# Filler matmuls on TensorE around the start of the second layer's stacked scores, and the semaphore they wait on

A Trainium2 kernel in raw Bass, reviewed for correctness before it was run.

## The reference

~~~python
import numpy as np
import jax
import jax.numpy as jnp
def _softmax(x, axis=-1):
    return jax.nn.softmax(x, axis=axis)
def _gelu(x):
    return jax.nn.gelu(x, approximate=True)
def _silu(x):
    return jax.nn.silu(x)
def _sigmoid(x):
    return jax.nn.sigmoid(x)
def _layernorm(x, axis=-1, eps=1e-05):
    m = jnp.mean(x, axis=axis, keepdims=True)
    v = jnp.var(x, axis=axis, keepdims=True)
    return (x - m) / jnp.sqrt(v + eps)
def _scatter_add(tgt, idx, src, axis=0):
    return tgt.at[idx].add(src)
def _segment_sum(src, seg, n):
    return jax.ops.segment_sum(src, seg, n)
kernel_name = 'mk_adaln_d2_jaxref_r8_28c836'
def setup_inputs(seed: int=0):
    np.random.seed(seed)
    _w = jnp.asarray
    def _L0_attn_setup():
        import jax, jax.numpy as jnp
        import numpy as np
        B, T, C = (2, 256, 128)
        NHEADS = 16
        HEAD_DIM = C // NHEADS
        THETA = 10000.0
        SCALE_BASE = 512.0
        GN_EPS = 1e-05
        def _rotate_half(x):
            x1 = x[..., 0::2]
            x2 = x[..., 1::2]
            return jnp.stack([-x2, x1], axis=-1).reshape(x.shape)
        def _rope_xpos(q, k, T):
            d = q.shape[-1]
            half = jnp.arange(0, d, 2, dtype=jnp.float32)
            inv_freq = 1.0 / THETA ** (half / d)
            t = jnp.arange(T, dtype=jnp.float32)
            freqs = t[:, None] * inv_freq[None, :]
            freqs = jnp.repeat(freqs, 2, axis=-1)
            scale_vec = (half + 0.4 * d) / (1.4 * d)
            power = (t - T // 2) / SCALE_BASE
            scale = scale_vec[None, :] ** power[:, None]
            scale = jnp.repeat(scale, 2, axis=-1)
            cos, sin = (jnp.cos(freqs), jnp.sin(freqs))
            q = q * (cos * scale) + _rotate_half(q) * (sin * scale)
            k = k * (cos / scale) + _rotate_half(k) * (sin / scale)
            return (q, k)
        def _decay_mask(T):
            gamma = 1.0 - 2.0 ** (-5.0 - jnp.arange(NHEADS, dtype=jnp.float32))
            idx = jnp.arange(T)
            diff = idx[:, None] - idx[None, :]
            causal = diff >= 0
            expn = jnp.where(causal, diff, 0).astype(jnp.float32)
            return jnp.where(causal[None], gamma[:, None, None] ** expn[None], 0.0)
        key = jax.random.key(seed)
        ks = jax.random.split(key, 4)
        s = 0.02
        return {'x': jax.random.normal(ks[0], (B, T, C), jnp.float32), 'w_qkv': jax.random.normal(ks[1], (3 * C, C), jnp.float32) * s, 'w_gated': jax.random.normal(ks[2], (C, C), jnp.float32) * s, 'w_proj': jax.random.normal(ks[3], (C, C), jnp.float32) * s, 'gn_weight': jnp.ones((C,), jnp.float32), 'gn_bias': jnp.zeros((C,), jnp.float32)}
    _L0_attn_in = _L0_attn_setup()
    def _L0_ffn_setup():
        import jax, jax.numpy as jnp
        import numpy as np
        D_MODEL, D_FF, N_EXPERTS, TOP_K = (128, 512, 8, 2)
        key = jax.random.key(seed)
        k0, k1, k2, k3 = jax.random.split(key, 4)
        x = jax.random.normal(k0, (2, 256, D_MODEL), dtype=jnp.float32)
        Wg = jax.random.normal(k1, (D_MODEL, N_EXPERTS), dtype=jnp.float32) * 0.02
        W1 = jax.random.normal(k2, (N_EXPERTS, D_MODEL, D_FF), dtype=jnp.float32) * 0.02
        b1 = jnp.zeros((N_EXPERTS, D_FF), dtype=jnp.float32)
        W2 = jax.random.normal(k3, (N_EXPERTS, D_FF, D_MODEL), dtype=jnp.float32) * 0.02
        b2 = jnp.zeros((N_EXPERTS, D_MODEL), dtype=jnp.float32)
        return {'x': x, 'Wg': Wg, 'W1': W1, 'b1': b1, 'W2': W2, 'b2': b2}
    _L0_ffn_in = _L0_ffn_setup()
    _L0_c = _w((lambda *s: np.random.randn(*s).astype(np.float32) * 0.05)(8, 128))
    _L0_wmod = _w((lambda *s: np.random.randn(*s).astype(np.float32) * 0.05)(128, 6 * 128) * 128 ** (-0.5))
    def _L1_attn_setup():
        import jax, jax.numpy as jnp
        import numpy as np
        D_MODEL = 128
        NUM_HEADS = 16
        HEAD_DIM = D_MODEL // NUM_HEADS
        CHUNK = 256
        BATCH = 1
        SEQ = 1024
        key = jax.random.key(seed)
        ks = jax.random.split(key, 5)
        hidden_states = jax.random.normal(ks[0], (BATCH, SEQ, D_MODEL), dtype=jnp.float32)
        scale = 0.02
        Wq = jax.random.normal(ks[1], (D_MODEL, D_MODEL), dtype=jnp.float32) * scale
        Wk = jax.random.normal(ks[2], (D_MODEL, D_MODEL), dtype=jnp.float32) * scale
        Wv = jax.random.normal(ks[3], (D_MODEL, D_MODEL), dtype=jnp.float32) * scale
        Wo = jax.random.normal(ks[4], (D_MODEL, D_MODEL), dtype=jnp.float32) * scale
        return {'hidden_states': hidden_states, 'Wq': Wq, 'Wk': Wk, 'Wv': Wv, 'Wo': Wo}
    _L1_attn_in = _L1_attn_setup()
    def _L1_ffn_setup():
        import jax, jax.numpy as jnp
        import numpy as np
        TOP_K = 2
        NUM_EXPERTS = 8
        B, T, H, F = (4, 256, 128, 512)
        key = jax.random.key(seed)
        ks = jax.random.split(key, 6)
        s_in = 1.0 / np.sqrt(H)
        s_ff = 1.0 / np.sqrt(F)
        return {'x': jax.random.normal(ks[0], (B, T, H), dtype=jnp.float32), 'router_w': jax.random.normal(ks[1], (NUM_EXPERTS, H), dtype=jnp.float32) * s_in, 'router_b': jax.random.normal(ks[2], (NUM_EXPERTS,), dtype=jnp.float32) * 0.01, 'gate_w': jax.random.normal(ks[3], (NUM_EXPERTS, F, H), dtype=jnp.float32) * s_in, 'up_w': jax.random.normal(ks[4], (NUM_EXPERTS, F, H), dtype=jnp.float32) * s_in, 'down_w': jax.random.normal(ks[5], (NUM_EXPERTS, H, F), dtype=jnp.float32) * s_ff}
    _L1_ffn_in = _L1_ffn_setup()
    _L1_c = _w((lambda *s: np.random.randn(*s).astype(np.float32) * 0.05)(8, 128))
    _L1_wmod = _w((lambda *s: np.random.randn(*s).astype(np.float32) * 0.05)(128, 6 * 128) * 128 ** (-0.5))
    _d = {'L0_attn_x': _L0_attn_in['x'], 'L0_attn_w_qkv': _L0_attn_in['w_qkv'], 'L0_attn_w_gated': _L0_attn_in['w_gated'], 'L0_attn_w_proj': _L0_attn_in['w_proj'], 'L0_attn_gn_weight': _L0_attn_in['gn_weight'], 'L0_attn_gn_bias': _L0_attn_in['gn_bias'], 'L0_ffn_Wg': _L0_ffn_in['Wg'], 'L0_ffn_W1': _L0_ffn_in['W1'], 'L0_ffn_b1': _L0_ffn_in['b1'], 'L0_ffn_W2': _L0_ffn_in['W2'], 'L0_ffn_b2': _L0_ffn_in['b2'], 'L0_c': _L0_c, 'L0_wmod': _L0_wmod, 'L1_attn_Wq': _L1_attn_in['Wq'], 'L1_attn_Wk': _L1_attn_in['Wk'], 'L1_attn_Wv': _L1_attn_in['Wv'], 'L1_attn_Wo': _L1_attn_in['Wo'], 'L1_ffn_router_w': _L1_ffn_in['router_w'], 'L1_ffn_router_b': _L1_ffn_in['router_b'], 'L1_ffn_gate_w': _L1_ffn_in['gate_w'], 'L1_ffn_up_w': _L1_ffn_in['up_w'], 'L1_ffn_down_w': _L1_ffn_in['down_w'], 'L1_c': _L1_c, 'L1_wmod': _L1_wmod}
    _x0 = _d['L0_attn_x']
    _d['L0_attn_x'] = jax.random.normal(jax.random.fold_in(jax.random.key(seed), 1), (8, 256, 128), dtype=_x0.dtype)
    del _x0
    return _d
def reference(L0_attn_x, L0_attn_w_qkv, L0_attn_w_gated, L0_attn_w_proj, L0_attn_gn_weight, L0_attn_gn_bias, L0_ffn_Wg, L0_ffn_W1, L0_ffn_b1, L0_ffn_W2, L0_ffn_b2, L0_c, L0_wmod, L1_attn_Wq, L1_attn_Wk, L1_attn_Wv, L1_attn_Wo, L1_ffn_router_w, L1_ffn_router_b, L1_ffn_gate_w, L1_ffn_up_w, L1_ffn_down_w, L1_c, L1_wmod):
    def _L0_attn_ref(x, w_qkv, w_gated, w_proj, gn_weight, gn_bias):
        import jax, jax.numpy as jnp
        import numpy as np
        B, T, C = (2, 256, 128)
        NHEADS = 16
        HEAD_DIM = C // NHEADS
        THETA = 10000.0
        SCALE_BASE = 512.0
        GN_EPS = 1e-05
        def _rotate_half(x):
            x1 = x[..., 0::2]
            x2 = x[..., 1::2]
            return jnp.stack([-x2, x1], axis=-1).reshape(x.shape)
        def _rope_xpos(q, k, T):
            d = q.shape[-1]
            half = jnp.arange(0, d, 2, dtype=jnp.float32)
            inv_freq = 1.0 / THETA ** (half / d)
            t = jnp.arange(T, dtype=jnp.float32)
            freqs = t[:, None] * inv_freq[None, :]
            freqs = jnp.repeat(freqs, 2, axis=-1)
            scale_vec = (half + 0.4 * d) / (1.4 * d)
            power = (t - T // 2) / SCALE_BASE
            scale = scale_vec[None, :] ** power[:, None]
            scale = jnp.repeat(scale, 2, axis=-1)
            cos, sin = (jnp.cos(freqs), jnp.sin(freqs))
            q = q * (cos * scale) + _rotate_half(q) * (sin * scale)
            k = k * (cos / scale) + _rotate_half(k) * (sin / scale)
            return (q, k)
        def _decay_mask(T):
            gamma = 1.0 - 2.0 ** (-5.0 - jnp.arange(NHEADS, dtype=jnp.float32))
            idx = jnp.arange(T)
            diff = idx[:, None] - idx[None, :]
            causal = diff >= 0
            expn = jnp.where(causal, diff, 0).astype(jnp.float32)
            return jnp.where(causal[None], gamma[:, None, None] ** expn[None], 0.0)
        Bx, Tx, Cx = x.shape
        qkv = x @ w_qkv.T
        q, k, v = jnp.split(qkv, 3, axis=-1)
        def to_heads(u):
            return u.reshape(Bx, Tx, NHEADS, HEAD_DIM).transpose(0, 2, 1, 3)
        q, k, v = (to_heads(q), to_heads(k), to_heads(v))
        q, k = _rope_xpos(q, k, Tx)
        mask = _decay_mask(Tx)
        scores = jnp.einsum('bhtd,bhsd->bhts', q, k) * HEAD_DIM ** (-0.5)
        scores = scores * mask[None]
        y = jnp.einsum('bhts,bhsd->bhtd', scores, v)
        y = y.transpose(0, 2, 1, 3).reshape(Bx, Tx, Cx)
        yt = y.transpose(0, 2, 1).reshape(Bx, NHEADS, HEAD_DIM, Tx)
        mean = yt.mean(axis=(2, 3), keepdims=True)
        var = yt.var(axis=(2, 3), keepdims=True)
        yn = (yt - mean) / jnp.sqrt(var + GN_EPS)
        yn = yn.reshape(Bx, Cx, Tx)
        yn = yn * gn_weight[None, :, None] + gn_bias[None, :, None]
        yn = yn.transpose(0, 2, 1)
        out = jax.nn.silu(x @ w_gated.T) * yn
        return out @ w_proj.T
    def _L0_ffn_ref(x, Wg, W1, b1, W2, b2):
        import jax, jax.numpy as jnp
        import numpy as np
        D_MODEL, D_FF, N_EXPERTS, TOP_K = (128, 512, 8, 2)
        B = x.shape[:-1]
        xs = x.reshape(-1, x.shape[-1])
        T = xs.shape[0]
        gate_logits = xs @ Wg
        weights, sel = jax.lax.top_k(gate_logits, TOP_K)
        weights = jax.nn.softmax(weights.astype(jnp.float32), axis=1).astype(x.dtype)
        h = jax.nn.relu(jnp.einsum('td,edf->etf', xs, W1) + b1[:, None, :])
        out_e = jnp.einsum('etf,efd->etd', h, W2) + b2[:, None, :]
        tok = jnp.arange(T)
        picked = out_e[sel, tok[:, None]]
        out = jnp.einsum('tk,tkd->td', weights, picked)
        return out.reshape(*B, x.shape[-1])
    def _L1_attn_ref(hidden_states, Wq, Wk, Wv, Wo):
        import jax, jax.numpy as jnp
        import numpy as np
        D_MODEL = 128
        NUM_HEADS = 16
        HEAD_DIM = D_MODEL // NUM_HEADS
        CHUNK = 256
        BATCH = 1
        SEQ = 1024
        B, S, D = hidden_states.shape
        H, hd, C = (NUM_HEADS, HEAD_DIM, CHUNK)
        Nc = S // C
        def split_heads(x):
            return x.reshape(B, S, H, hd).transpose(0, 2, 1, 3).reshape(B, H, Nc, C, hd)
        q = split_heads(hidden_states @ Wq.T)
        k = split_heads(hidden_states @ Wk.T)
        v = split_heads(hidden_states @ Wv.T)
        scores = jnp.einsum('bhnqd,bhnkd->bhnqk', q, k) / np.sqrt(hd).astype(jnp.float32)
        causal = jnp.tril(jnp.ones((C, C), dtype=bool))
        scores = jnp.where(causal, scores, -jnp.inf)
        attn = jax.nn.softmax(scores, axis=-1)
        out = jnp.einsum('bhnqk,bhnkd->bhnqd', attn, v)
        out = out.reshape(B, H, S, hd).transpose(0, 2, 1, 3).reshape(B, S, D)
        return out @ Wo.T
    def _L1_ffn_ref(x, router_w, router_b, gate_w, up_w, down_w):
        import jax, jax.numpy as jnp
        import numpy as np
        TOP_K = 2
        NUM_EXPERTS = 8
        B, T, H, F = (4, 256, 128, 512)
        logits = jnp.einsum('bth,eh->bte', x, router_w) + router_b
        topv, topi = jax.lax.top_k(logits, TOP_K)
        gates = jax.nn.softmax(topv, axis=-1)
        def body(acc, inputs):
            e, gw, uw, dw = inputs
            w = jnp.sum(gates * (topi == e), axis=-1)
            h = jax.nn.silu(jnp.einsum('bth,fh->btf', x, gw)) * jnp.einsum('bth,fh->btf', x, uw)
            y = jnp.einsum('btf,hf->bth', h, dw)
            return (acc + y * w[..., None], None)
        init = jnp.zeros_like(x)
        xs = (jnp.arange(NUM_EXPERTS), gate_w, up_w, down_w)
        out, _ = jax.lax.scan(body, init, xs)
        return out
    x = L0_attn_x
    mod = (_silu(L0_c) @ L0_wmod).reshape(L0_c.shape[0], 6, 1, -1)
    sa, ca, ga, sb, cb, gb = (mod[:, 0], mod[:, 1], mod[:, 2], mod[:, 3], mod[:, 4], mod[:, 5])
    ga = (2 * (ga >= 0) - 1) * jnp.maximum(jnp.abs(ga), 0.25)
    gb = (2 * (gb >= 0) - 1) * jnp.maximum(jnp.abs(gb), 0.25)
    h = _layernorm(x, axis=-1) * (1 + ca) + sa
    x = x + ga * _L0_attn_ref(h, L0_attn_w_qkv, L0_attn_w_gated, L0_attn_w_proj, L0_attn_gn_weight, L0_attn_gn_bias)
    h = _layernorm(x, axis=-1) * (1 + cb) + sb
    x = x + gb * _L0_ffn_ref(h, L0_ffn_Wg, L0_ffn_W1, L0_ffn_b1, L0_ffn_W2, L0_ffn_b2)
    mod = (_silu(L1_c) @ L1_wmod).reshape(L1_c.shape[0], 6, 1, -1)
    sa, ca, ga, sb, cb, gb = (mod[:, 0], mod[:, 1], mod[:, 2], mod[:, 3], mod[:, 4], mod[:, 5])
    ga = (2 * (ga >= 0) - 1) * jnp.maximum(jnp.abs(ga), 0.25)
    gb = (2 * (gb >= 0) - 1) * jnp.maximum(jnp.abs(gb), 0.25)
    h = _layernorm(x, axis=-1) * (1 + ca) + sa
    x = x + ga * _L1_attn_ref(h, L1_attn_Wq, L1_attn_Wk, L1_attn_Wv, L1_attn_Wo)
    h = _layernorm(x, axis=-1) * (1 + cb) + sb
    x = x + gb * _L1_ffn_ref(h, L1_ffn_router_w, L1_ffn_router_b, L1_ffn_gate_w, L1_ffn_up_w, L1_ffn_down_w)
    return x
_drawn_inputs = setup_inputs
def setup_inputs(seed=0):
    import zlib
    import numpy as np
    out = dict(_drawn_inputs(seed))
    spreads = {'L0_attn_gn_weight': (1.0, 0.6),
     'L0_attn_gn_bias': (0.0, 0.8),
     'L0_ffn_b1': (0.0, 0.8),
     'L0_ffn_b2': (0.0, 0.388)}
    factors = {'L0_attn_w_qkv': 6.275,
     'L0_attn_w_gated': 6.124,
     'L0_attn_w_proj': 5.859,
     'L0_ffn_W1': 4.225,
     'L0_ffn_W2': 3.42,
     'L1_attn_Wq': 8.0,
     'L1_attn_Wk': 8.0,
     'L1_attn_Wv': 8.0,
     'L1_attn_Wo': 8.0,
     'L1_ffn_router_b': 27.988}
    for name, (base, spread) in spreads.items():
        noise = np.random.default_rng([zlib.crc32(name.encode()), seed]).standard_normal(out[name].shape)
        drawn = base * np.exp(spread * noise) if base else spread * noise
        out[name] = jnp.asarray(drawn.astype(out[name].dtype))
    for name, factor in factors.items():
        out[name] = (out[name] * factor).astype(out[name].dtype)
    return out
~~~

## The kernel before

This version failed with a semaphore race:

~~~text
SemaphoreRace: PE (I-1983) waits for semaphore $128 stacked1_0 >= 16, which can be met by SP (I-119) (incremented it to 16) and also by SP (I-123) (incremented it to 80): on hardware the wait may pass after either.
~~~

Parts that the change does not touch are left out, as marked.

~~~python
from contextlib import ExitStack
from itertools import zip_longest
import numpy as np
import concourse.bass as bass
from concourse import mybir
F32 = mybir.dt.float32
BF16 = mybir.dt.bfloat16
I32 = mybir.dt.int32
U32 = mybir.dt.uint32
ALU = mybir.AluOpType
ACT = mybir.ActivationFunctionType
AX_X = mybir.AxisListType.X
P = 128
NB, T, C = 8, 256, 128
H, HD = 16, 8
E, F = 8, 512
TOK = NB * T
NT = TOK // P
KT = T // P
FK = F // P
CHOICES = 2
TILES = (CHOICES * TOK + E * (P - 1)) // P
RING = 4
EPS = 1e-5
FLOOR = 0.25
BIG = 3.0e38
PARTS = 3
HALF_ROWS = 64
MAX_ROW = 48
HH = H // 2
SLOTS = 12
MAX_LATE = 4
LAST_LOADS = 4
LANES = 4
STACKS = 4
TWO_ONES = float(np.array([0x3F803F80], np.uint32).view(np.float32)[0])
CONST_COLS = [("ident", P), ("causal", P), ("same_head", P),
# ... lines 38 to 43 left out
CONST_N = _o
D_MAJOR = np.arange(C).reshape(H, HD).T.reshape(-1)
def shape_constants():
# ... lines 47 to 52 left out
    d, h = p % HD, p // HD
    half = np.arange(0, HD, 2)
    inv_freq = 1.0 / 10000.0 ** (half / HD)
    t = np.arange(T)
    angle = t[None, :] * inv_freq[d // 2][:, None]
    scale = ((half + 0.4 * HD) / (1.4 * HD))[d // 2][:, None] ** ((t - T // 2) / 512.0)[None, :]
    gamma = (1.0 - 2.0 ** (-5.0 - h))[:, None]
    q_side = scale * gamma ** (t - P)[None, :] * HD ** -0.5
# ... lines 61 to 119 left out
def adaln_layers(nc, ins, out):
    ctx = ExitStack()
    with ctx:
        def sb(name, shape, dt=F32):
            return ctx.enter_context(nc.sbuf_tensor(name, [P] + shape, dt))
        def dram(name, shape, dt=F32):
            return nc.dram_tensor(name, shape, dt, kind="Internal").ap()
        handle = Named(lambda name: ctx.enter_context(nc.semaphore(name)))
# ... lines 128 to 130 left out
        X = sb("X", [NT, C])
# ... lines 132 to 169 left out
        V = sb("V", [2, KT, 8 * 48])
# ... lines 171 to 263 left out
        bank = [ctx.enter_context(nc.psum_tensor(f"bank{i}", [P, 512], F32)) for i in range(4)]
        pair = [ctx.enter_context(nc.psum_tensor(f"pair{i}", [P, 1024], F32)) for i in range(2)]
        P0, P1, P2, Y0 = bank
        HIDDEN = P1[:, :], P2[:, :]
        UP = Y0[:, :], pair[0][:, 0:512]
        Y_ROWS = pair[0][:, 512:512 + C], pair[1][:, 0:C]
# ... lines 270 to 286 left out
        LAG = {0: dict(scores=1, back=2, route=3, last=4, logits=4), 1: dict(max_rows=2, mods=3, back=4, logits=5, last=5)}
# ... lines 288 to 293 left out
        EXP_LEAD = SLOTS * LAG[1]["mods"]
        MAX_LEAD = SLOTS + MAX_LATE
        STEPS = {l: range(-1, NB + LAG[l]["last"]) for l in range(2)}
# ... lines 297 to 422 left out
        def _(pe):
# ... lines 424 to 443 left out
                    i = pe.matmul(P1[:, side * T:(side + 1) * T], w_qks[:, side * C:(side + 1) * C], h_t[:, b % 2],
                                  start=True, stop=True)
                i.then_inc(sem["qks_ps"], 1)
            def project_v(l, b, ps):
                for k in range(KT):
                    i = pe.matmul(ps[:, k * P:(k + 1) * P], h_t[:, b % 2, k * P:(k + 1) * P], w_v[:, :],
                                  start=True, stop=True)
                if l == 0:
                    i = pe.matmul(ps[:, T:2 * T], w_gate[:, :], h_t[:, b % 2], start=True, stop=True)
                i.then_inc(sem[f"v_ps{l}"], 1)
            def retention_scores(b, g):
                if g == 0:
                    pe.wait_ge(sem["q_heads"], b + 1)
                at_least(pe, sem["masked"], 4 * b + g - 1)
                ch = g // 2
                for n in range(2):
                    rows = slice(32 * (2 * (g % 2) + n), 32 * (2 * (g % 2) + n + 1))
                    i = pe.matmul(pair[g % 2][:, n * 512:(n + 1) * 512].rearrange("p (j t) -> p j t", j=4),
                                  qk[rows, b % 3, T + ch * P:T + (ch + 1) * P], q_heads[b % 2][rows, :, ch * P:(ch + 1) * P],
                                  start=True, stop=True)
                i.then_inc(sem["scores0"], 1)
            def retention_pv(b, g):
                pe.wait_ge(sem["masked"], 4 * b + g + 1)
                ch = g // 2
                if g == 0:
                    pe.wait_ge(sem["v_0"], b + 1)
                    at_least(pe, sem["y_kept"], b)
                for j in range(4):
                    for n in range(2):
                        quad = 2 * (g % 2) + n
                        at = 32 * (4 * quad + j)
                        i = pe.matmul(Y0[32 * quad:32 * quad + 32, ch * P:(ch + 1) * P], v_wide[b % 4][:, ch, at:at + 32],
                                      probs[:, 2 * (g % 2) + n, j * P:(j + 1) * P], start=(j == 0), stop=(j == 3 and ch == 0),
                                      skip_group_check=True)
                i.then_inc(sem["pv_0"], 1)
            def keys_to_tokens(b):
                at_least(pe, sem["x_mid0"], cnt(b - 2))
                at_least(pe, sem["rot_b"], cnt(b))
                pe.wait_ge(sem["qk0"], b + 1)
                pe.transpose(P1[:, 0:P], qk[:, b % 3, T:T + P], const("ident")).then_inc(sem["k_tok_ps"], 1)
            def key_value_state(b):
                pe.wait_ge(sem["k_tok"], b + 1)
                at_least(pe, sem["rot_a"], cnt(b + 1))
                at_least(pe, sem["h2_t0"], cnt(b - 3))
                v = v_wide[b % 4][:, 0, :].rearrange("p (q x) -> p q x", q=4)
                v = [v[:, :, 40 * j:40 * j + HD] for j in range(4)]
                for j in range(4):
                    i = pe.matmul(P0[:, j * 32:(j + 1) * 32].rearrange("p (q e) -> p q e", q=4), k_tok[:, :], v[j],
                                  start=True, stop=True)
                i.then_inc(sem["state_ps"], 1)
            def state_to_y(b):
                pe.wait_ge(sem["state"], b + 1)
                pe.matmul(Y0[:, P:T], state[:, :], qk[:, b % 3, P:T], start=False, stop=True, skip_group_check=True)\
                  .then_inc(sem["y_ps0_done"], 1)
            def average_heads(b):
                pe.wait_ge(sem["gn_sq"], b + 1)
                at_least(pe, sem["gated0"], cnt(b + 1))
                at_least(pe, sem["logits0"], cnt(b - 2))
                pe.matmul(P2[:, 0:2], const("head_avg"), gn_mv[:, :], start=True, stop=True).then_inc(sem["gn_avg_ps"], 1)
            def project_out(l, b):
                pe.wait_ge(sem[f"o_t{l}"], base[f"o_t{l}"] + b + 1)
                pe.wait_ge(sem[f"w_out{l}"], base[f"w_out{l}"] + b + 1)
                for k in range(KT):
                    i = pe.matmul(P1[:, k * P:(k + 1) * P], o_t[:, b % 2, k * P:(k + 1) * P], w_out[:, b % 2, :],
                                  start=True, stop=True)
                i.then_inc(sem[f"out_ps{l}"], 1)
            def transpose_h2(l, b):
                pe.wait_ge(sem[f"h_tok{l}"], base[f"h_tok{l}"] + 2 * (b + 1))
                for k in range(KT):
                    i = pe.transpose(P0[:, k * P:(k + 1) * P], h_tok[:, b % 2, k], const("ident"))
                i.then_inc(sem[f"h2_ps{l}"], 1)
            def route_logits(l, b):
                pe.wait_ge(sem[f"h2_t{l}"], base[f"h2_t{l}"] + b + 1)
                if b == 0 and l == 0:
                    pe.wait_ge(sem["late_in"], 16 * 5)
                for k in range(KT):
                    i = pe.matmul((P2, P0)[l][:, k * E:(k + 1) * E], h2_t[:, k * P:(k + 1) * P], router_w[:, l, :],
                                  start=True, stop=True)
                i.then_inc(sem[f"logits_ps{l}"], 1)
            pe.wait_ge(sem["mod_in"], 32)
            pe.wait_ge(sem["silu_c"], 1)
            for l in range(2):
                for k in range(6):
                    i = pe.matmul(P2[:, (6 * l + k) * NB:(6 * l + k + 1) * NB], mod_w[:, l, k * C:(k + 1) * C],
                                  sc_t[:, l, :], start=True, stop=True)
            i.then_inc(sem["mod_t_ps"], 1)
            for s in STEPS[0]:
                b = stages(0, s)
                a, m, z, y = b["front"], b["scores"], b["back"], b["route"]
                if a is not None:
                    at_least(pe, sem["rot_a"], cnt(s - 1))
                    at_least(pe, sem["state"], cnt(s - 2))
                    at_least(pe, sem["h2_t0"], cnt(s - 4))
                    transpose_x(0, a)
                if m is not None:
                    retention_scores(m, 0)
                    retention_scores(m, 1)
                    if m == 0:
                        pe.wait_ge(sem["mod_rows"], 1)
                    keys_to_tokens(m)
                if z is not None:
                    average_heads(z)
                if s == 0:
                    pe.wait_ge(sem["mod_t"], 8)
                    pe.transpose(P1[:, 0:P], mod_pad[:, :], const("ident")).then_inc(sem["mod_rows_ps"], 1)
                if a is not None:
                    project_qk(0, a)
                    if s == 0:
                        pe.wait_ge(sem["mod_rows"], 1)
                    project_qks(a)
                if m is not None:
                    retention_pv(m, 0)
                    retention_scores(m, 2)
                if a is not None:
                    if a == 0:
                        pe.wait_ge(sem["mod_t"], 8)
                    at_least(pe, sem["gated0"], cnt(a - 1))
                    at_least(pe, sem["gn_avg"], cnt(s - 2))
                    at_least(pe, sem["logits0"], cnt(s - 4))
                    project_v(0, a, P2)
                if m is not None:
                    retention_pv(m, 1)
                    retention_scores(m, 3)
                    key_value_state(m)
                if z is not None:
                    at_least(pe, sem["rot_b"], cnt(s))
                    at_least(pe, sem["k_tok"], cnt(s - 1))
                    project_out(0, z)
                if m is not None:
                    retention_pv(m, 2)
                    retention_pv(m, 3)
                    state_to_y(m)
                if y is not None:
                    at_least(pe, sem["rot_a"], cnt(s))
                    at_least(pe, sem["state"], cnt(s - 1))
                    transpose_h2(0, y)
                    at_least(pe, sem["gated0"], cnt(s))
                    at_least(pe, sem["gn_avg"], cnt(s - 2))
                    at_least(pe, sem["logits0"], cnt(s - 4))
                    route_logits(0, y)
            def routing(l):
                pe.wait_ge(sem[f"picked_b{l}"], base[f"picked_b{l}"] + 1)
                pe.wait_ge(sem[f"tiles_before_b{l}"], base[f"tiles_before_b{l}"] + 1)
                if l == 0:
                    pe.wait_ge(sem["bf16_consts"], 5)
                flat = lambda t: t[:, :, :].rearrange("p e i -> p (e i)")
                pe.matmul(P0[:, 0:P], before_b[:, :], flat(picked_b), start=True, stop=False)
                pe.matmul(P0[:, 0:P], ones_b[:, :], flat(tiles_before_b), start=False, stop=True)\
                  .then_inc(sem[f"ranks_ps{l}"], 1)
                pe.wait_ge(sem[f"total_b{l}"], base[f"total_b{l}"] + 1)
                pe.matmul(P1[:, 0:E], ones_b[:, :], total_b[:, :], start=True, stop=True).then_inc(sem[f"counts_ps{l}"], 1)
                pe.wait_ge(sem[f"hot_vals{l}"], base[f"hot_vals{l}"] + 2)
                for n in range(CHOICES * NT):
                    pe.wait_ge(sem[f"hot_lane{l}"], base[f"hot_lane{l}"] + n + 1)
                    pe.matmul(P2[:, 0:2 * TILES], hot_lane[:, n % (4 * LANES), :], hot_vals[:, n].rearrange("p a j -> p (a j)"),
                              start=(n == 0), stop=(n == CHOICES * NT - 1)).then_inc(sem[f"slot_ps{l}"], 1)
            def expert_tiles(l):
                def transpose_rows(n, r, uses):
                    pe.wait_ge(sem[f"gathered{r}_{l}"], base[f"gathered{r}_{l}"] + 16 * (uses + 1))
                    pe.transpose(P0[:, 0:P], x_rows[:, r, :], const("ident")).then_inc(sem[f"x_t_e_ps{l}"], 1)
                def first(n, r):
                    pe.wait_ge(sem[f"x_t{l}"], base[f"x_t{l}"] + n + 1)
                    pe.wait_ge(sem[f"w_now{l}"], base[f"w_now{l}"] + 2 * n + 2)
                    if l == 0:
                        at_least(pe, sem["act_hid0"], n - 1)
                    at_least(pe, sem[f"hid_t{l}"], n - 1, base[f"hid_t{l}"])
                    for which, (banks, done) in enumerate(((HIDDEN, f"hidden_ps{l}"), (UP, "up_ps"))[:l + 1]):
                        for k in range(FK):
                            at = banks if l == 1 or k < FK // 2 else UP
                            i = pe.matmul(at[r % 2][:, k * P:(k + 1) * P], w_now[:, r % 2, which, k * P:(k + 1) * P],
                                          x_t[:, r % 2, :], start=True, stop=True)
                        i.then_inc(sem[done], 1)
                def second(n, r):
                    at_least(pe, sem[f"y_rows{l}"], n - 1, base[f"y_rows{l}"])
                    pe.wait_ge(sem[f"w2_now{l}"], base[f"w2_now{l}"] + (n + 1) * (2 - l))
                    if l == 0:
                        pe.wait_ge(sem["act_hid0"], n + 1)
                    pe.wait_ge(sem[f"hid_t{l}"], base[f"hid_t{l}"] + n + 1)
                    for k in range(FK):
                        i = pe.matmul(Y_ROWS[r % 2], hid_t[:, r % 2, k * P:(k + 1) * P], w2_now[:, r % 2, k, :],
                                      start=(k == 0), stop=(k == FK - 1))
                    i.then_inc(sem[f"y_ps{l}"], 1)
                def step(n, r, uses):
                    first(n, r)
                    if exists(n + 1):
                        transpose_rows(n + 1, (r + 1) % RING, uses + (r + 1) // RING)
                    if exists(n - 1):
                        second(n - 1, (r - 1) % RING)
                transpose_rows(0, 0, 0)
                all_tiles(step)
                second(TILES - 1, (TILES - 1) % RING)
            routing(0)
            expert_tiles(0)
            half = [[pair[i][:, k * 512:(k + 1) * 512] for k in range(2)] for i in range(2)]
            def constant_products(ps, n):
                for _ in range(n):
                    pe.matmul(ps[:, :].rearrange("p (n s) -> p n s", n=4), ident_b[:, :],
                              iota_b[:, :].unsqueeze(1).broadcast_to((P, 4, P)), start=True, stop=True)
            def first_stacks():
                pe.wait_ge(sem["part3_1"], base["part3_1"] + 1)
                constant_products(half[1][0], 14)
                for n in range(1, 12):
                    pe.wait_ge(sem["stacked1_0"], base["stacked1_0"] + 16 * n)
                    constant_products(half[1][0], 2)
            def max_cells(g):
                a, i = (g - 2) // 6 % 2, (g - 2) % 6
                if i < 2:
                    return a, 0, P, [4 * i + n for n in range(4)]
                return a, P, T, [2 * (i - 2) + n for n in range(2)]
            def max_scores(b, g):
                ps = half[0][g % 2]
                if g == 0:
                    pe.wait_ge(sem[f"stacked1_{b % 2}"], base[f"stacked1_{b % 2}"] + 192 * (b // 2 + 1))
                at_least(pe, sem["maxed"], SLOTS * b + g - 1)
                r = b % STACKS
                a, t0, keys, heads = max_cells(g)
                rows = slice(a * HALF_ROWS, a * HALF_ROWS + MAX_ROW)
                for n, h in enumerate(heads):
                    yield pe.matmul(ps[:, n * keys:(n + 1) * keys], q_half[rows, r, h * T + t0:h * T + t0 + P],
                                    k_half[rows, r, h * T:h * T + keys], start=(n == 0), stop=False,
                                    skip_group_check=True)
            def max_mask(b, g):
                _, _, keys, heads = max_cells(g)
                blocks = half[0][g % 2].rearrange("p (n s) -> p n s", n=len(heads))[:, :, keys - P:keys]
                pe.matmul(blocks, ident_b[:, :], neg_mask[:, :].unsqueeze(1).broadcast_to((P, len(heads), P)), start=False,
                          stop=True, skip_group_check=True).then_inc(sem["scores_max"], 1)
            def exp_scores(b, g):
                ps = half[1][g % 2]
                if g == 0:
                    pe.wait_ge(sem[f"max_in{b % 2}"], 32 * (b // 2 + 1))
                at_least(pe, sem["exped"], SLOTS * b + g - 1)
                r = b % STACKS
                for n, (h, s0, t0, cols) in enumerate(exp_cells(g)):
                    rows, at = slice(h // HH * HALF_ROWS, (h // HH + 1) * HALF_ROWS), h % HH * T
                    i = pe.matmul(ps[:, n * cols:(n + 1) * cols], k_half[rows, r, at + s0:at + s0 + P],
                                  q_half[rows, r, at + t0:at + t0 + cols], start=True, stop=True)
                    if n == 3:
                        i.then_inc(sem["scores_exp"], 1)
                    yield i
            def softmax_pv(b, g):
                bank, quad = (Y0, P2)[b % 2], g // 3
                a, j = quad // 2, quad % 2
                if is_diagonal(g):
                    pe.wait_ge(sem["probs_causal"], diagonals(b, g))
                else:
                    pe.wait_ge(sem["exped"], SLOTS * b + g + 1)
                if g == 0:
                    at_least(pe, sem["softmax_y"], b - 1)
                    pe.wait_ge(sem["v_1"], base["v_1"] + b + 1)
                for n, (h, s0, t0, cols) in enumerate(exp_cells(g)):
                    at = 48 * (4 * a + n) + 16 * j
                    out = 2 * t0 + a * P
                    i = pe.matmul(bank[32 * n:32 * n + 32, out:out + P], v_packed[b % 4][:, s0 // P, at:at + 32],
                                  probs[:, g % 4, n * P:(n + 1) * P], start=(g == 0), stop=(g == SLOTS - 1),
                                  skip_group_check=True)
                i.then_inc(sem["pv_1"], 1)
            def max_to_rows(b):
                pe.wait_ge(sem["max_parts"], 2 * (b + 1))
                for k in range(KT):
                    i = pe.transpose(P0[0:2 * H, k * 64:(k + 1) * 64].bitcast(BF16), max_parts[:, b % 2, k], ident_b[:, :])
                i.then_inc(sem["max_t_ps"], 1)
            def output_by_token(b):
                pe.wait_ge(sem["softmax_y"], b + 1)
                for k in range(4):
                    i = pe.transpose(P1[:, k * P:(k + 1) * P], y_keep[:, b % 2, k * P:(k + 1) * P], const("ident"))
                i.then_inc(sem["y_tok_ps"], 1)
            def output_by_channel(b):
                pe.wait_ge(sem["y_tok"], b + 1)
                for k in range(KT):
                    i = pe.transpose(P1[:, k * P:(k + 1) * P], y_tok[:, k, :], const("ident"))
                i.then_inc(sem["o_t_ps"], 1)
            for s in STEPS[1]:
                b = stages(1, s)
                a, mx, z, y = b["front"], b["max_rows"], b["back"], b["logits"]
                for g in range(SLOTS):
                    w, i = group_at(s, g, EXP_LEAD - 1)
                    m, j = group_at(s, g, MAX_LEAD - 1)
                    if (m, j) == (0, 0):
                        first_stacks()
                    for _ in zip_longest(exp_scores(w, i) if w is not None else (), max_scores(m, j) if m is not None else ()):
                        pass
                    if m is not None:
                        max_mask(m, j)
                    elif w is not None:
                        constant_products(half[0][g % 2], 1)
                    w, i = group_at(s, g, EXP_LEAD + 1)
                    if w is not None:
                        softmax_pv(w, i)
                    if g == 0 and a is not None:
                        at_least(pe, sem["max_t"], cnt(s - 3))
                        transpose_x(1, a)
                    if g == 1 and y is not None:
                        at_least(pe, sem["h_t1"], cnt(s), base["h_t1"])
                        at_least(pe, sem["max_t"], cnt(s - 3))
                        transpose_h2(1, y)
                    if g == 2 and a is not None:
                        at_least(pe, sem["h2_t1"], cnt(s - 5), base["h2_t1"])
                        project_qk(1, a)
                    if g == 2 and z is not None:
                        at_least(pe, sem["v_1"], cnt(s - 1), base["v_1"])
                        output_by_token(z)
                    if g == 5 and z is not None:
                        output_by_channel(z)
                    if g == 5 and y is not None:
                        at_least(pe, sem["part1_1"], cnt(s), base["part1_1"])
                        at_least(pe, sem["rest1_1"], cnt(s), base["rest1_1"])
                        route_logits(1, y)
                    if g == 7 and mx is not None:
                        at_least(pe, sem["part1_1"], cnt(s), base["part1_1"])
                        at_least(pe, sem["rest1_1"], cnt(s), base["rest1_1"])
                        at_least(pe, sem["logits1"], cnt(s - 5), base["logits1"])
                        max_to_rows(mx)
                    if g == 7 and z is not None:
                        project_out(1, z)
                    if g == 9 and a is not None:
                        at_least(pe, sem["x_mid1"], cnt(s - 4), base["x_mid1"])
                        project_v(1, a, P1)
            routing(1)
            expert_tiles(1)
        @block.vector
        def _(ve):
            def norm_stats(l, which, b):
                tag = f"{l}_{which}"
                for k in range(KT):
                    ve.bn_stats(stats[:, which, k], X[:, b * KT + k, :]).then_inc(sem[f"stats{tag}"], 1)
                ve.wait_ge(sem[f"stats{tag}"], base[f"stats{tag}"] + 2 * (b + 1))
                for k in range(KT):
                    ve.bn_aggr(mv[:, which, k], stats[:, which, k]).then_inc(sem[f"mv{tag}"], 1)
                ve.wait_ge(sem[f"mv{tag}"], base[f"mv{tag}"] + 2 * (b + 1))
                ve.tensor_scalar(var_eps[:, which, :], mv[:, which, :, 1], EPS, None, ALU.add).then_inc(sem[f"var{tag}"], 1)
            def norm_apply(l, which, b):
                tag = f"{l}_{which}"
                ve.wait_ge(sem[f"rstd{tag}"], base[f"rstd{tag}"] + b + 1)
                if which == 0:
                    at_least(ve, sem[f"x_t_ps{l}"], cnt(b - 2), base[f"x_t_ps{l}"])
                else:
                    at_least(ve, sem[f"h_mul{l}"], cnt(b - 2), base[f"h_mul{l}"])
                for k in range(KT):
                    ve.tensor_scalar(xh[:, which, b % 2, k], X[:, b * KT + k, :], mv[:, which, k, 0:1], rstd[:, which, k:k + 1],
                                     ALU.subtract, ALU.mult).then_inc(sem[f"xh{tag}"], 1)
            def read_logits(l, b):
                ve.wait_ge(sem[f"logits_ps{l}"], base[f"logits_ps{l}"] + b + 1)
                dst = logits[:, :, b * KT:(b + 1) * KT].rearrange("p e k -> p k e")
                src = (P2, P0)[l][:, 0:KT * E].rearrange("p (k e) -> p k e", e=E)
                if l == 0:
                    ve.tensor_copy(dst, src).then_inc(sem[f"logits{l}"], 1)
                else:
                    ve.tensor_tensor(dst, src, router_b[:, :].unsqueeze(1).broadcast_to((P, KT, E)), ALU.add)\
                      .then_inc(sem[f"logits{l}"], 1)
            def add_to_x(l, b):
                ve.wait_ge(sem[f"out_ps{l}"], base[f"out_ps{l}"] + b + 1)
                xs = X[:, b * KT:(b + 1) * KT, :]
                ve.tensor_tensor(xs, P1[:, 0:T].rearrange("p (k c) -> p k c", k=KT), xs, ALU.add)\
                  .then_inc(sem[f"x_mid{l}"], 1)
            def mask_scores(b, g):
                ve.wait_ge(sem["scores0"], 4 * b + g + 1)
                at_least(ve, sem["pv_0"], 4 * b + g - 1)
                if b == 0 and g == 0:
                    ve.wait_ge(sem["consts_in"], 16)
                ve.tensor_tensor(probs[:, 2 * (g % 2):2 * (g % 2) + 2, :].rearrange("p a (n t) -> p (a n) t", t=P),
                                 pair[g % 2][:, :].rearrange("p (n t) -> p n t", t=P),
                                 const("causal").unsqueeze(1).broadcast_to((P, 8, P)), ALU.mult).then_inc(sem["masked"], 1)
            def group_stats(b):
                ve.wait_ge(sem["y_kept"], b + 1)
                ve.bn_stats(gn_stats[:, :], y_t[:, b % 3, :]).then_inc(sem["gn_stats"], 1)
                ve.wait_ge(sem["gn_stats"], 2 * b + 1)
                at_least(ve, sem["gn_avg_ps"], b)
                ve.bn_aggr(gn_mv[:, :], gn_stats[:, :]).then_inc(sem["gn_stats"], 1)
                ve.wait_ge(sem["gn_stats"], 2 * b + 2)
                ve.scalar_tensor_tensor(out=gn_mv[:, 1:2], in0=gn_mv[:, 0:1], scalar=gn_mv[:, 0:1], in1=gn_mv[:, 1:2],
                                        op0=ALU.mult, op1=ALU.add).then_inc(sem["gn_sq"], 1)
            def group_var(b):
                ve.wait_ge(sem["gn_avg"], b + 1)
                ve.scalar_tensor_tensor(out=gn_ve[:, 0:1], in0=gn_avg[:, 0:1], scalar=gn_avg[:, 0:1], in1=gn_avg[:, 1:2],
                                        op0=ALU.mult, op1=ALU.subtract).then_inc(sem["gn_neg"], 1)
                ve.wait_ge(sem["gn_neg"], b + 1)
                ve.tensor_scalar(gn_ve[:, 1:2], gn_ve[:, 0:1], -1.0, EPS, ALU.mult, ALU.add).then_inc(sem["gn_var"], 1)
            def group_apply(b):
                ve.wait_ge(sem["gn_rstd"], b + 1)
                if b == 0:
                    ve.wait_ge(sem["late_in"], 16 * 5)
                ve.tensor_tensor(gn_ab[:, 0:1], gn_rstd[:, :], gn[:, 0:1], ALU.mult).then_inc(sem["gn_a"], 1)
                ve.wait_ge(sem["gn_a"], b + 1)
                ve.scalar_tensor_tensor(out=gn_ab[:, 1:2], in0=gn_avg[:, 0:1], scalar=gn_ab[:, 0:1], in1=gn[:, 1:2],
                                        op0=ALU.mult, op1=ALU.subtract).then_inc(sem["gn_b"], 1)
                ve.wait_ge(sem["gn_b"], b + 1)
                at_least(ve, sem["o_t0"], b)
                ve.tensor_scalar(y_n[:, :], y_t[:, b % 3, :], gn_ab[:, 0:1], gn_ab[:, 1:2], ALU.mult, ALU.subtract)\
                  .then_inc(sem["y_n"], 1)
            def rotate(b):
                ve.wait_ge(sem["qk_ps0"], b + 1)
                at_least(ve, sem["qk0"], b)
                if b == 0:
                    ve.wait_ge(sem["rotary_in"], 16)
                ve.tensor_tensor(rot[:, 0], P0[:, :], rotary[:, 0], ALU.mult).then_inc(sem["rot_a"], 1)
                ve.wait_ge(sem["qks_ps"], b + 1)
                ve.tensor_tensor(rot[:, 1], P1[:, :], rotary[:, 1], ALU.mult).then_inc(sem["rot_b"], 1)
            def mask_state(b):
                ve.wait_ge(sem["state_ps"], b + 1)
                at_least(ve, sem["y_ps0_done"], b)
                by_quad = lambda t: t.rearrange("p (q j e) -> p j q e", q=4, j=4)
                ve.tensor_tensor(by_quad(state[:, :]), P0[:, 0:C].rearrange("p (j q e) -> p j q e", j=4, q=4),
                                 by_quad(const("same_head")), ALU.mult).then_inc(sem["state"], 1)
            ve.memset(ones[:, :], 1.0).then_inc(sem["first_memsets"], 1)
# ... lines 848 to 905 left out
            def routing(l):
# ... lines 907 to 913 left out
                L = logits[:, :, :]
# ... lines 915 to 1458 left out
def kernel(**inputs):
# ... lines 1460 to 1490 left out
    ins = {k: nc.dram_tensor(f"in_{k}", v.shape, mybir.dt.from_np(v.dtype), kind="ExternalInput").ap()
           for k, v in arrays.items()}
    out = nc.dram_tensor("out_x", (NB, T, C), F32, kind="ExternalOutput").ap()
# ... lines 1494 to 1497 left out
~~~

## The change

While the first batch's split query and key parts travel to DRAM and back into `q_half` and `k_half`, TensorE would sit idle. `first_stacks` fills that gap with constant matmuls into an unused PSUM half, so that the array stays busy until the first `max_scores`. The new version no longer steps through partial counts of `stacked1_0`. It runs ten products, waits once for the parts to be written out, then runs thirty-two more before the full 192-count wait in `max_scores`.

~~~diff
--- before.py
+++ after.py
@@ -640,12 +640,11 @@
                     pe.matmul(ps[:, :].rearrange("p (n s) -> p n s", n=4), ident_b[:, :],
                               iota_b[:, :].unsqueeze(1).broadcast_to((P, 4, P)), start=True, stop=True)
             def first_stacks():
                 pe.wait_ge(sem["part3_1"], base["part3_1"] + 1)
-                constant_products(half[1][0], 14)
-                for n in range(1, 12):
-                    pe.wait_ge(sem["stacked1_0"], base["stacked1_0"] + 16 * n)
-                    constant_products(half[1][0], 2)
+                constant_products(half[1][0], 10)
+                pe.wait_ge(sem["parts_out1_0"], base["parts_out1_0"] + 16)
+                constant_products(half[1][0], 32)
             def max_cells(g):
                 a, i = (g - 2) // 6 % 2, (g - 2) % 6
                 if i < 2:
                     return a, 0, P, [4 * i + n for n in range(4)]
~~~

## The check

The check is the build for the chip, then a run in the instruction-level simulator with its race detector on. The run must end, and the outputs must be finite and agree with the reference within bounds. The ways it can end:

A. it passes
B. a data race: two accesses to the same memory (SBUF, PSUM or DRAM) that nothing orders, a PSUM bank conflict among them
C. a semaphore race: a wait that different increments can meet, or an increment or clear that is not ordered with a wait and can change what the wait sees
D. deadlock or hang: instructions wait on each other for ever, whether the build finds the cycle, the simulator stops, or the run times out
E. NaN or inf turns up in an output or on the way
F. wrong values: finite, but they differ from the reference by more than the check allows
G. a read of memory that was never written or still holds another tile's data, or an access out of bounds
H. the build refuses the kernel: no space, an operand or instruction that the hardware rules do not allow, or a check of the builder such as low-precision accumulation
I. the chip stops the program with an error

## The review, before the run

**The semaphore that failed.** `stacked1_0` receives twelve DMAs of 16 per batch. The old waits at `16 * n` named partial sums of transfers in flight together, so any of them could satisfy a wait. All eleven are gone. The remaining reader on PE, `base["stacked1_{b % 2}"] + 192 * (b // 2 + 1)`, waits for the full total. Safe.

**The new wait, `parts_out1_0 >= base + 16`.** It is sound if batch 0 writes its parts with one DMA on this semaphore. With one DMA per part, 16 of 48 would be the same fault again. The issuing code is not shown. The plural name, the per-parity semaphore and the wait on `part3_1` just before suggest one transfer after the last part. Batch 2's increment should follow batch 0's completion, because the stacking DMAs must wait for the parts before they read them.

**Deadlock.** The stacks already need the parts in DRAM, and `max_scores(0, 0)` already needs the stacks. The wait adds no new dependency. Safe.

**`half[1][0]` in `first_stacks`.** This is `pair[1][:, 0:512]`, last used as `Y_ROWS[1]` in layer 0. The wait on `part3_1` comes after layer 1's x exists, hence after the last `y_rows0` read. The next user is `exp_scores(0, 0)`, also on PE. Each product is 4 × 128 = 512 columns, one bank, with `start=True`. Its result is never read. Safe.

**Operands.** `ident_b` and `iota_b` are constants, and the earlier version already multiplied them here. Safe.

**The other use of the filler.** In the layer-1 slot loop, `elif w is not None: constant_products(half[0][g % 2], 1)` runs once max groups have ended. Taking `group_at` as a divmod of `12 * s + g - lead`:

- `MAX_LEAD - 1` is 15, so the last group (7, 11) is at position 15 + 95 = 110, which is s = 9, g = 2. It writes `half[0][11 % 2]`, or `half[0][1]`.
- Position 111 is g = 3. There m is None and w is 76, or (6, 4), so the filler writes `half[0][3 % 2]`, again `half[0][1]`.
- The reader of (7, 11) releases the bank through `maxed` reaching 96. PE last waited in `max_scores(7, 11)` for `SLOTS * b + g - 1` = 94. The filler itself waits for nothing.

The PE waits between the two writes are these:

- `softmax_pv(6, 1)` waits on `exped` or `probs_causal`.
- `output_by_token(5)` waits on `softmax_y >= 6`.
- `exp_scores(6, 4)` waits on `exped >= 75`.

All concern exp groups up to index 74 or batch 5. None should imply that the max of group 95 has been read. A later wait that does imply it is `max_parts >= 16` in `max_to_rows(7)`, at g = 7, position 115.

The odd lead makes g and j opposite in parity. The filler therefore hits the very bank that the max reduction should be reading in that slot. At position 112 the filler also writes `half[0][0]`, which holds (7, 10), with no wait for `maxed` 95.

The Trainium skill's page "PSUM — Partial Sum Buffer" says that TensorE writing a bank and quadrant while VectorE reads it is not arbitrated by the hardware. Here the data itself would also be overwritten. The old run stopped on a wait near position 15, so this tail may never have been reached.

**Least trusted place.** The `half[0][g % 2]` filler after the last max group. It is ordered only if the unseen max reader sits before something PE already waited for. The issue count of `parts_out1_0` comes second.

**Numerics.** Unchanged if the banks are ordered.

Chances: A 0.33, B 0.48, C 0.11, D 0.02, E 0.01, F 0.02, G 0.01, H 0.01, I 0.01.

Forecast: B

## The result

The version failed with a data race.

~~~text
PsumBankConflict: PSUM bank conflict (core 0): PE WRITE(pair0) and the earlier DVE READ(pair0) both use PSUM bank 5, partitions 0-31, and nothing orders them: the earlier instruction is DVE instruction #761 and engine PE is only synchronized with DVE instructions through #759. Two engines may not access one 2048-byte PSUM bank within the same 32-partition quadrant at the same time, reads included and whether or not their bytes overlap (here partitions 0-127 on DVE and 0-127 on PE): the bank is one single-ported RAM per partition and the hardware does not arbitrate. On trn2 the NEFF runs to completion and NRT reports TRAINIUM_NC_ERROR_TYPE_PSUM_COLLISION (NRT_EXEC_COMPLETED_WITH_ERR, code 1004), a colliding read can return corrupted data and a colliding Activation or DVE write is mostly dropped; measured for every pairing of a PE write, an Activation read or write and a DVE read or write in one block, clean across quadrants and across banks. Order the two with a semaphore wait, or put them on different banks. (neuron-cc's scheduler fences such pairs, in a pass concourse does not run; Tile serializes the accesses to each PSUM bank.)
Prior Instruction I-7030 : DVE TensorReduce wait:S[scores_max]>=96 out=[dt.float32@row_max_set+26:[[32, 128], [1, 2]]] in=[dt.float32@pair0_set+512:[[1024, 128], [256, 2], [1, 256]]] op=AluOpType.max axis=AxisListType.X  update:S[maxed]++1
Current Instruction I-3454 :  PE Matmult out=[dt.float32@pair0_set+512:[[1024, 128], [1, 512]]] in=[dt.bfloat16@iota_b_set:[[128, 128], [0, 4], [1, 128]], dt.bfloat16@ident_b_set:[[128, 128], [1, 128]]] start_tensor_calc=True stop_tensor_calc=True tile_size=(128, 128) tile_position=(0, 0) 
~~~

## The repair

A later version passed the same check. Against the failing version:

~~~diff
--- before.py
+++ after.py
@@ -717,19 +717,20 @@
                 for g in range(SLOTS):
                     w, i = group_at(s, g, EXP_LEAD - 1)
                     m, j = group_at(s, g, MAX_LEAD - 1)
                     if (m, j) == (0, 0):
                         first_stacks()
                     for _ in zip_longest(exp_scores(w, i) if w is not None else (), max_scores(m, j) if m is not None else ()):
                         pass
                     if m is not None:
                         max_mask(m, j)
-                    elif w is not None:
+                    elif w is not None and s > w + 2 and w == NB - 1:
+                        pe.wait_ge(sem["maxed"], SLOTS * NB)
                         constant_products(half[0][g % 2], 1)
                     w, i = group_at(s, g, EXP_LEAD + 1)
                     if w is not None:
                         softmax_pv(w, i)
                     if g == 0 and a is not None:
                         at_least(pe, sem["max_t"], cnt(s - 3))
                         transpose_x(1, a)
                     if g == 1 and y is not None:
                         at_least(pe, sem["h_t1"], cnt(s), base["h_t1"])
~~~

## Why

**The fault.** The conflict lies outside the changed lines. In the layer-1 slot loop, these two lines write PSUM without waiting for its reader:

`elif w is not None:`
`constant_products(half[0][g % 2], 1)`

`half[0]` is `pair[0]`, the same two banks that `max_scores` and `max_mask` fill and that the max reduction reads.

**The reader.** The prior instruction is a DVE TensorReduce that waits for `scores_max` >= 96. `max_mask` increments `scores_max` once per group, and `SLOTS * NB` is 96, so this is the reduction of the last group, (7, 11). Its input, 2 × 256 columns at `pair0_set+512`, matches `max_cells(11)`: two heads, `T` keys. It lies in `half[0][1]`. Four `bank` tensors and then `pair0` put that in bank 5.

**The writer.** The PE Matmult takes `iota_b` and `ident_b` and writes 512 columns at the same place. That is `constant_products` on `half[0][1]`.

**The order.** Take `group_at` as a divmod of `12 * s + g - lead`; its body is not printed.

- `MAX_LEAD - 1` is 15, so (7, 11) is issued at position 15 + 95 = 110, which is s = 9, g = 2. Just before, PE waits for `maxed` >= 12 · 7 + 11 - 1 = 94. That covers the reductions of groups 0 to 93 only.
- Position 111 is g = 3. `m` is None and `w` is 6, so the filler writes `half[0][1]`, where (7, 11) has just been put.
- The PE waits between the two concern earlier groups of the exp side, `softmax_y` and `v_1`. Nothing there waits for `maxed` 96.

The message agrees: PE is synchronized with DVE only through #759, and the reduction is #761. If reductions are neighbours on DVE, #759 is group 93, but the DVE order is not printed.

The same filler lines are in the version before. That run reported the race on `stacked1_0`, which belongs to `first_stacks`, called at (0, 0), long before this tail. That it would have met this conflict later is inferred, not run.

**The repair.** Two lines matter:

`elif w is not None and s > w + 2 and w == NB - 1:`
`pe.wait_ge(sem["maxed"], SLOTS * NB)`

The wait is a real cure. The reduction itself carries `update:S[maxed]++1`, so 96 means every max group has been read. It did not deadlock in the version that passed: `max_mask(7, 11)`, which the last reduction waits for, stands earlier in PE order.

The condition moves the filler later. By the same count, fillers stood at positions 111 to 130 before. Now they run only where `w` is 7 and s is 10, positions 120 to 130. That keeps PE from stalling on the reduction at position 111 and costs nine fillers.

**Not settled.** No run separates the two parts. The wait alone would order the fillers behind the reductions, but it was not run, and whether DVE can reach the last reduction while PE holds at position 111 is not printed. The condition alone might also pass, since `max_to_rows(7)` at s = 9, g = 7 waits for `max_parts` >= 16, but the producer of `max_parts` is not printed.

The edited lines of `first_stacks` have nothing to do with this failure. No semaphore race was reported on them here, and the repair leaves them as they are in a version that passed.

## On a chip

It could do harm on a chip, whenever the two overlap in time: the Trainium skill's page "PSUM — Partial Sum Buffer" reports that a TensorE write and a VectorE read of one bank and quadrant at the same time are not arbitrated, end with status 1004, and return wrong data to the reader. By the code there is a second harm, since a filler that lands before the reduction replaces the scores whose maximum is taken.

## The review in hindsight

The review was right. The step that decided it was following `constant_products` to its other caller, which the change does not touch, and counting the tail of the loop: (7, 11) at position 110 in `half[0][1]`, the next filler at position 111 in `half[0][3 % 2]`, and PE's last `maxed` wait at 94 where 96 was needed. Listing PE waits between the two writes made an indirect order unlikely, though the list left out the `v_1` wait before `output_by_token(5)`.

It also explained why an unchanged line could fail now, with "The old run stopped on a wait near position 15, so this tail may never have been reached."

The 0.33 left on a pass rested on the max reader, whose code is left out, so that doubt was fair. The suspicion about the `parts_out1_0` count, given 0.11, was not borne out: no race was reported on it, and the later version passed without changing it.

## What to carry to other kernels

A filler matmul whose result nobody reads is still a PSUM write, and it needs the same wait on the bank's last reader as a useful one. When a loop's real work ends before its filler does, count the tail: the real work carried the semaphore waits, and they stop with it. When a version that stopped early is repaired, review the code after the old stopping point as well, because the earlier run did not test it.
